# A change to a kernel

A Trainium2 kernel in raw Bass. Each change is traced through the code before it is run; then its result is given, and at the end why.

## The inputs

From the reference program:

~~~python
kernel_name = 'mk_flamingo_gated_d1_seqx_r4_5f485a'
~~~

The reference program's inputs, by name, type and shape:

~~~text
x: float32 [4, 512, 1024]
ctx_4096: float32 [4, 64, 1024]
g_xattn: float32 [1]
g_ffn: float32 [1]
L0_xattn_Wq: float32 [4096, 1024]
L0_xattn_Wk: float32 [1024, 1024]
L0_xattn_Wv: float32 [1024, 1024]
L0_xattn_Wd: float32 [1024, 4096]
L0_ffn_w_gate: float32 [512, 1024]
L0_ffn_s_wgate: float32 [512]
L0_ffn_w_up: float32 [512, 1024]
L0_ffn_s_wup: float32 [512]
L0_ffn_w_down: float32 [1024, 512]
L0_ffn_s_wdown: float32 [1024]
L0_ffn_inv_gate: float32 [1024]
L0_ffn_inv_up: float32 [1024]
L0_ffn_inv_inter: float32 [512]
~~~

## The kernel

This version passes the check below. Parts that the changes do not touch are left out, as marked.

~~~python
from contextlib import ExitStack
import numpy as np
import concourse.bass as bass
from concourse import mybir
F32 = mybir.dt.float32
F32R = mybir.dt.float32r
BF16 = mybir.dt.bfloat16
ACT = mybir.ActivationFunctionType
ALU = mybir.AluOpType
AX_X = mybir.AxisListType.X
P = 128
BATCH, SEQ, DIM = 4, 512, 1024
HEADS, KV_HEADS, HD, KEYS = 32, 8, 128, 64
FFN = 512
HALVES = 2
EC = DIM // P
FC = FFN // P
HTOK = BATCH * SEQ // HALVES
HTILES = HTOK // P
TILES = HALVES * HTILES
PTILES = SEQ // P
HKEYS = BATCH * KEYS // HALVES
PAIRS = HEADS // 2
GROUPS = KV_HEADS
HB = BATCH // HALVES
BT = SEQ // P
UPG = 2 * HB
UNITS = GROUPS * UPG
OPG = HB * 2 * BT
VPG = 8
WDS = 3
CH = 512
# ... lines 33 to 40 stand in the diff
QMAX = 127.0
LIMIT = 10.0
MASKED = -3.0e38
# ... lines 44 to 63 left out
def gated_block(nc, x, ctx_t, g_att, g_ffn, wq_t, wk_t, wv_t, wd_t, wg_t, wu_t, wo_t,
                s_gate, s_up, s_down, inv_gate, inv_up, inv_inter, consts, out):
    kv_dram = nc.dram_tensor("kv_scratch", (HALVES * GROUPS, P, 3, HKEYS), F32, kind="Internal").ap()
    x1_dram = nc.dram_tensor("x1_scratch", (TILES, P, DIM), F32, kind="Internal").ap()
    root = ExitStack()
    with root:
        def sem(name):
            return root.enter_context(nc.semaphore(name))
        def sb(stack, name, shape, dt):
            return stack.enter_context(nc.sbuf_tensor(name, [P] + shape, dt))
# ... lines 74 to 83 left out
        psum = root.enter_context(nc.psum_tensor("psum", [P, 8 * CH], F32))
        def bank(b, n=1):
# ... lines 86 to 98 left out
        with ExitStack() as s:
# ... lines 100 to 114 left out
            wd_hi = sb(s, "wd_hi", [WDS, CH], F32R)
            with ExitStack() as over:
                wd_raw = sb(over, "wd_raw", [WDS, CH], F32)
            wd_lo = sb(s, "wd_lo", [WDS, CH], F32R)
            rot = sb(s, "rot", [2, 2, CH], F32)
            red = sb(s, "red", [3, 2 * BT], F32)
            xn = sb(s, "xn", [DIM], F32)
# ... lines 122 to 130 stand in the diff
            ib = sb(s, "ib", [2, FFN], BF16)
            qi = sb(s, "qi", [2, FC, P], BF16)
            xi = sb(s, "xi", [2, FFN], F32)
            sb(s, "gap_a", [TO_XT - FAR], F32)
            xa = sb(s, "xa", [2, DIM], F32)
# ... lines 136 to 146 stand in the diff
            v_sd = sb(s, "v_sd", [DIM], F32)
# ... lines 148 to 154 stand in the diff
        eps_set, gate_done = sem("eps_set"), sem("gate_done")
        ctx_hi_done = sem("ctx_hi_done")
        ctx_lo_done = [sem("ctx_lo_done0"), sem("ctx_lo_done1")]
# ... lines 158 to 164 left out
        norm2_done = sem("norm2_done")
        xt_ps, xt_hi_done, xt_lo_done = sem("xt_ps"), sem("xt_hi_done"), sem("xt_lo_done")
        wq_in = [sem(f"wq_in{k}") for k in range(2)]
        wd_in = [sem(f"wd_in{k}") for k in range(WDS)]
# ... lines 169 to 171 left out
        qa_done, q_done = sem("qa_done"), sem("q_done")
        ropea_done, ropeb_done, rope_done = sem("ropea_done"), sem("ropeb_done"), sem("rope_done")
        s_done, mask_done, max_done, sub_done, exp_done = sem("s_done"), sem("mask_done"), sem("max_done"), sem("sub_done"), sem("exp_done")
        sum_done, rcp_done, share_done, p_done = sem("sum_done"), sem("rcp_done"), sem("share_done"), sem("p_done")
        pt_ps, pt_hi_done, pt_lo_done = sem("pt_ps"), sem("pt_hi_done"), sem("pt_lo_done")
        vw_ps, vw_hi_done, vw_lo_done = sem("vw_ps"), sem("vw_hi_done"), sem("vw_lo_done")
# ... lines 178 to 184 stand in the diff
        amax_done, imax_done = sem("amax_done"), sem("imax_done")
        scale_done, inv_done, rg_done, ru_done = sem("scale_done"), sem("inv_done"), sem("rg_done"), sem("ru_done")
        tg_ps, tu_ps, qg_done, qu_done = sem("tg_ps"), sem("tu_ps"), sem("qg_done"), sem("qu_done")
# ... lines 188 to 193 left out
        Q_BANK, S_BANK, T_BANK, O_BANK, V_BANK = 0, 2, 3, 4, 6
# ... lines 195 to 208 left out
            if t < 3:
                return rot[:, t - 1, :, :].rearrange("p a n -> p (a n)")
            return far[:, 2 * (t - 3), :]
# ... lines 212 to 218 stand in the diff
            def load_ctx(c):
                rows = slice(c * EC // 2, (c + 1) * EC // 2)
                sp.dma_start(ctx[:, rows, :], ctx_t[:, rows, :]).then_inc(ctx_in[c], 16)
            load_ctx(0)
            for b in range(KVB):
# ... lines 224 to 232 left out
                if b == 1:
                    sp.dma_start(gates[:, 0:1], g_att.partition_broadcast(P)).then_inc(gate_in, 16)
                    sp.dma_start(gates[:, 1:2], g_ffn.partition_broadcast(P)).then_inc(gate_in, 16)
                sp.dma_start(acc[:, b, :], x[b, :, :]).then_inc(x_in[b], 16)
            def load_wq(pair):
                dst = wq_raw[:, pair % 2, :].rearrange("p (c j h d) -> p c j h d", j=2, h=2, d=64)
                src = wq_t[pair % PAIRS, :, :].rearrange("p (c h j d) -> p c h j d", h=2, j=2, d=64)
                for h in range(2):
                    for j in range(2):
                        sp.dma_start(dst[:, :, j, h, :], src[:, :, h, j, :]).then_inc(wq_in[pair % 2], 16)
            def load_wd(v):
                g, n, p, hd = (v // VPG) % GROUPS, (v % VPG) // 4, (v // 2) % 2, v % 2
                k = 2 * n + hd
                sp.dma_start(wd_raw[:, v % WDS, :], wd_t[2 * g + p, :, k * CH:(k + 1) * CH]).then_inc(wd_in[v % WDS], 16)
# ... lines 247 to 249 left out
            def store(part, src):
                for h in range(HALVES):
                    sp.dma_start(kv_dram[h * GROUPS:(h + 1) * GROUPS, :, part, :].rearrange("g p k -> p g k"),
                                 src[:, :, h * HKEYS:(h + 1) * HKEYS]).then_inc(kv_store, 16)
# ... lines 254 to 264 left out
            def load_k(gg):
                for r in range(2):
                    for j in range(2):
                        src = kv_dram[gg, j * 64:(j + 1) * 64, 0, :].rearrange("p (b k) -> p b k", b=HB)
                        dst = kblk[r * 64:(r + 1) * 64, j, 1:3, :] if r else kblk[0:64, j, 0:4:3, :]
                        sp.dma_start(dst, src).then_inc(k_in, 16)
# ... lines 271 to 278 left out
            def next_values(gg):
                if gg < HALVES * GROUPS:
                    sp.wait_ge(vw_ps, VPG * gg)
                    load_v(gg)
            def store_rows(half, t):
                sp.wait_ge(o_done, (half * GROUPS + GROUPS - 1) * OPG + (t // BT) * 2 * BT + BT + t % BT + 1)
                sp.dma_start(x1_dram[half * HTILES + t, :, :], acc[:, t, :]).then_inc(x1_store[t], 16)
            load_k(0)
            load_v(0)
            for half in range(HALVES):
                for u in range(UNITS):
                    unit, gg = half * UNITS + u, half * GROUPS + u // UPG
                    if u % 2 == 0 and unit // 2 + 1 < HALVES * PAIRS:
                        if unit >= 2:
                            sp.wait_ge(q_done, unit)
# ... lines 294 to 310 left out
                    if u == 3 and half == 1:
                        for t in range(HTILES):
                            sp.wait_ge(x1_store[t], 16)
                            sp.wait_ge(part_done, TILES + t + 1)
                            sp.dma_start(acc[:, t, :], x[HTILES + t, :, :]).then_inc(x_in[t], 16)
                if half == 0:
                    sp.wait_ge(part_done, TILES)
# ... lines 318 to 320 left out
                    sp.wait_ge(s_done, UNITS)
# ... lines 322 to 324 left out
                    next_values(GROUPS)
                    sp.wait_ge(xt_ps, HTILES + 1)
                    sp.dma_start(xn[:, :], x[TILES - 1, :, :]).then_inc(xl_in[HTILES - 1], 16)
                    sp.wait_ge(o_ps, GROUPS * OPG - 2 * BT)
                    for t in range(3, HTILES - 1):
                        sp.dma_start(rows_of(1, t), x[HTILES + t, :, :]).then_inc(xl_in[t], 16)
                    for t in range(HTILES):
# ... lines 332 to 345 stand in the diff
                sp.wait_ge(x1_store[n % HTILES], 16 * (n // HTILES + 1))
                sp.dma_start(xa[:, n % 2, :], x1_dram[n, :, :]).then_inc(xa_in[n % 2], 16)
            def load_sum(n):
                if there(n - 2):
                    sp.wait_ge(sum2_done, n - 1)
                sp.dma_start(xb[:, n % 2, :], x1_dram[n, :, :]).then_inc(xb_in[n % 2], 16)
# ... lines 352 to 363 stand in the diff
            for k in range(4):
                sp.wait_ge(out_store[k], 16 * (TILES // 4))
        @block.tensor
        def _(pe):
            def three(dst, a_hi, a_lo, b_hi, b_lo, start, stop):
                pe.matmul(dst, a_hi, b_hi, start=start, stop=False)
                pe.matmul(dst, a_hi, b_lo, start=False, stop=False)
# ... lines 371 to 398 left out
            def turn_rows(half, t):
# ... lines 400 to 402 left out
                if half == 1 and t == 0:
                    pe.wait_ge(ropeb_done, UNITS)
                if half == 1 and t == BT:
                    pe.wait_ge(o_done, GROUPS * OPG)
                if half == 1 and t == BT + 1:
                    pe.wait_ge(vw_lo_done, 2 * GROUPS * VPG)
# ... lines 409 to 411 left out
            def queries(unit, part):
                half, b, pair, slot = unit // UNITS, unit % 2, unit // 2, (unit // 2) % 2
                j, c = part // 4, part % 4
                if j == 0 and c == 0:
                    if unit % UNITS < 2:
                        pe.wait_ge(xt_lo_done, half * HTILES + (b + 1) * BT)
# ... lines 418 to 428 left out
                if c == 3:
                    ins.then_inc(q_done if j else qa_done, 1)
            def score(unit):
# ... lines 432 to 442 left out
            def turn_probs(unit):
                pe.wait_ge(p_done, unit + 1)
                if unit:
                    pe.wait_ge(pt_lo_done, unit)
                for t in range(BT):
                    ins = pe.transpose(p_turned[:, t * P:(t + 1) * P], prob[:, 2 * t:2 * t + 2, :].rearrange("p a b -> p (a b)"), ident)
                ins.then_inc(pt_ps, 1)
            def values(gg, i):
                v, hd = gg * VPG + i, i % 2
                if i == 0:
                    pe.wait_ge(v_in, 32 * (gg + 1))
                pe.wait_ge(wd_lo_done, v + 1)
                if v >= 2:
                    pe.wait_ge(vw_lo_done, 2 * (v - 1))
                keys = slice(hd * KEYS, hd * KEYS + HKEYS)
                three(bank(V_BANK + i % 2), v_t[:, 0, keys], v_t[:, 1, keys], wd_hi[:, v % WDS, :], wd_lo[:, v % WDS, :],
                      True, True).then_inc(vw_ps, 1)
            def outputs(gg, c):
# ... lines 461 to 467 left out
                cols, dst = slice(n * CH, (n + 1) * CH), bank(O_BANK + c % 2)
# ... lines 469 to 474 left out
            def slot(half, u):
# ... lines 476 to 548 left out
                if kind == 3:
# ... lines 550 to 557 left out
                    if filled:
                        outputs(gg - 1, 15)
                    turn_probs(unit - 2)
                    queries(unit, 3)
                    score(unit - 1)
                    queries(unit, 4)
                    values(gg, 4)
                    queries(unit, 5)
# ... lines 566 to 603 stand in the diff
                pe.wait_ge(qg_done, n + 1)
                if there(n - 1):
                    pe.wait_ge(go_done, n)
                for ec in range(EC):
                    ins = pe.matmul(bank(4), qg[:, n % 2, ec, :], wg[:, ec, :], start=(ec == 0), stop=(ec == EC - 1))
                ins.then_inc(g_ps, 1)
            def up(n):
                if n == 0:
                    pe.wait_ge(fw_in[1], 16)
# ... lines 613 to 618 left out
            def down(n):
                if n == 0:
                    pe.wait_ge(fw_in[2], 16)
# ... lines 622 to 627 left out
            def turn_gate(n):
                pe.wait_ge(rg_done, n + 1)
                for ec in range(EC):
                    ins = pe.transpose(bank(0, 2)[:, ec * P:(ec + 1) * P], xg[:, n % 2, ec * P:(ec + 1) * P], ident)
                ins.then_inc(tg_ps, 1)
            def turn_up(n):
                pe.wait_ge(ru_done, n + 1)
                for ec in range(EC):
                    ins = pe.transpose(bank(2, 2)[:, ec * P:(ec + 1) * P], xu[:, n % 2, ec * P:(ec + 1) * P], ident)
                ins.then_inc(tu_ps, 1)
            def turn_inter(n):
                pe.wait_ge(ri_done, n + 1)
                if there(n - 1):
                    pe.wait_ge(r_done, n)
# ... lines 642 to 648 stand in the diff
                    gate(s - 1)
                    up(s - 1)
                if there(s):
                    turn_gate(s)
                if there(s - 2):
                    turn_inter(s - 2)
                if there(s):
                    turn_up(s)
        @block.scalar
        def _(act):
            def split_ctx(c):
                rows = slice(c * EC // 2, (c + 1) * EC // 2)
                act.wait_ge(ctx_in[c], 16)
                act.activation(ctx_hi[:, rows, :], ctx[:, rows, :], ACT.Copy).then_inc(ctx_hi_done, 1)
# ... lines 663 to 669 left out
            def split_wq(pair, k):
                cols = slice(k * CH, (k + 1) * CH)
                act.wait_ge(wq_in[pair % 2], 64 * (pair // 2 + 1))
                act.activation(wq_hi[:, pair % 2, cols], wq_raw[:, pair % 2, cols], ACT.Copy).then_inc(wq_hi_done, 1)
            def split_wd(v):
                if v < HALVES * GROUPS * VPG:
                    act.wait_ge(wd_in[v % WDS], 16 * (v // WDS + 1))
                    act.activation(wd_hi[:, v % WDS, :], wd_raw[:, v % WDS, :], ACT.Copy).then_inc(wd_hi_done, 1)
# ... lines 678 to 690 left out
            def root(n, half):
                act.wait_ge(stat_done, HTILES * n)
                act.activation(newton[:, 0, :], mv[:, half * HTILES:(half + 1) * HTILES, 1], ACT.Sqrt, bias=eps[:, 0:1]).then_inc(root_done, 1)
            root(1, 0)
            act.wait_ge(gate_in, 32)
            act.activation(gates[:, :], gates[:, :], ACT.Tanh).then_inc(gate_done, 1)
            def copy_rows(half, t):
                act.wait_ge(xt_ps, half * HTILES + t + 1)
                act.activation(xt_hi[:, :, t * P:(t + 1) * P],
                               turn_banks(half, t).rearrange("p (c n) -> p c n", c=EC), ACT.Copy).then_inc(xt_hi_done, 1)
            def copy_probs(unit):
                p, b, gg = (unit // HB) % 2, unit % HB, unit // UPG
                act.wait_ge(pt_ps, unit + 1)
                if gg >= 1:
                    act.wait_ge(o_ps, (gg - 1) * OPG + (b + 1) * 2 * BT)
                act.activation(pt_hi[:, p, b, :], p_turned, ACT.Copy).then_inc(pt_hi_done, 1)
            def copy_values(gg, i):
                n, p, hd = i // 4, (i // 2) % 2, i % 2
                act.wait_ge(vw_ps, gg * VPG + i + 1)
                if gg >= 1:
                    act.wait_ge(o_ps, (gg - 1) * OPG + (3 + n) * BT)
                cols = slice(n * CH, (n + 1) * CH)
                for bl in range(HB):
                    rows = slice(64 * ((hd + bl) % 2), 64 * ((hd + bl) % 2) + 64)
                    act.activation(vw_hi[rows, p, bl, cols], bank(V_BANK + i % 2)[rows, :], ACT.Copy).then_inc(vw_hi_done, 1)
            def exponential(unit):
                act.wait_ge(sub_done, unit + 1)
                act.activation(prob[:, :, :], prob[:, :, :], ACT.Exp, scale=SCALE).then_inc(exp_done, 1)
# ... lines 719 to 721 left out
            def slot(half, u):
# ... lines 723 to 754 left out
                if kind == 3:
# ... lines 756 to 761 left out
                    copy_probs(unit - 2)
                    next_wq(unit, 3)
                    split_wd(VPG * gg + 6)
                    exponential(unit - 1)
                    copy_values(gg, 4)
                    copy_values(gg, 5)
                if half == 0 and u == UNITS - 2:
# ... lines 769 to 797 stand in the diff
                    act.wait_ge(xg_done, n - 1)
                    act.wait_ge(xu_done, n - 1)
                if n == HTILES:
                    act.wait_ge(norm2_done, 2)
                act.activation(yb[:, n % 2, :], xa[:, n % 2, :], ACT.Identity, scale=rstd2[:, n:n + 1],
                               bias=shift2[:, n:n + 1]).then_inc(y_done, 1)
            def evacuate_gate(n):
                act.wait_ge(tg_ps, n + 1)
                act.activation(qg[:, n % 2, :, :].rearrange("p c n -> p (c n)"), bank(0, 2), ACT.Copy, bias=-MAGIC).then_inc(qg_done, 1)
            def evacuate_up(n):
                act.wait_ge(tu_ps, n + 1)
                act.activation(qu[:, n % 2, :, :].rearrange("p c n -> p (c n)"), bank(2, 2), ACT.Copy, bias=-MAGIC).then_inc(qu_done, 1)
# ... lines 810 to 812 left out
            def round_rows(n):
                act.wait_ge(inv_done, n + 1)
                act.activation(xg[:, n % 2, :], xg[:, n % 2, :], ACT.Copy, scale=sc[:, n % 2, 4:5], bias=MAGIC).then_inc(rg_done, 1)
                act.activation(xu[:, n % 2, :], xu[:, n % 2, :], ACT.Copy, scale=sc[:, n % 2, 5:6], bias=MAGIC).then_inc(ru_done, 1)
            def round_inter(n):
                act.wait_ge(iinv_done, n + 1)
                act.activation(xi[:, n % 2, :], xi[:, n % 2, :], ACT.Copy, scale=sc[:, n % 2, 7:8], bias=MAGIC).then_inc(ri_done, 1)
            def silu(n):
                act.wait_ge(go_done, n + 1)
# ... lines 822 to 830 stand in the diff
                    evacuate_gate(s - 1)
                    evacuate_up(s - 1)
                if there(s + 1):
                    rows(s + 1)
                if there(s):
                    round_rows(s)
                if there(s - 2):
# ... lines 838 to 843 stand in the diff
                pool.tensor_tensor(dst, full, hi.bitcast(F32), ALU.subtract).then_inc(done, 1)
            pool.wait_ge(ctx_hi_done, 2)
            lower(ctx_lo[:, EC // 2:, :], ctx[:, EC // 2:, :], ctx_hi[:, EC // 2:, :], ctx_lo_done[1])
            def split_wq(pair, k):
                cols = slice(k * CH, (k + 1) * CH)
                pool.wait_ge(wq_hi_done, 4 * pair + k + 1)
                lower(wq_lo[:, pair % 2, cols], wq_raw[:, pair % 2, cols], wq_hi[:, pair % 2, cols], wq_lo_done)
            def split_wd(v):
                if v < HALVES * GROUPS * VPG:
                    pool.wait_ge(wd_hi_done, v + 1)
                    lower(wd_lo[:, v % WDS, :], wd_raw[:, v % WDS, :], wd_hi[:, v % WDS, :], wd_lo_done)
# ... lines 855 to 857 left out
            def add_turned(unit):
                pool.wait_ge(ropeb_done, unit + 1)
                pool.tensor_tensor(rot[:, 0, :, :], rot[:, 0, :, :], rot[:, 1, :, :], ALU.add).then_inc(rope_done, 1)
            def slot(half, u):
# ... lines 862 to 870 left out
                if kind == 1:
# ... lines 872 to 874 left out
                    if unit > 1:
                        split_wd(VPG * gg + 1)
                        split_wd(VPG * gg + 2)
                if kind == 2:
# ... lines 879 to 884 stand in the diff
                    split_wd(VPG * gg + 4)
                    next_wq(unit, 2)
                    split_wd(VPG * gg + 5)
                    next_wq(unit, 3)
                    split_wd(VPG * gg + 6)
            for t in range(BT):
                split_wq(0, t)
                if t < WDS:
                    split_wd(t)
            for half in range(HALVES):
                for u in range(UNITS):
                    slot(half, u)
# ... lines 897 to 905 stand in the diff
                    pool.wait_ge(tu_ps, n - 1)
                pool.tensor_tensor(xu[:, n % 2, :], yb[:, n % 2, :], v_iu[:, :], ALU.mult).then_inc(xu_done, 1)
# ... lines 908 to 911 left out
            def scale_inter(n):
                pool.wait_ge(ib_done, n + 1)
                if there(n - 2):
                    pool.wait_ge(ti_ps, n - 1)
                pool.tensor_tensor(xi[:, n % 2, :], ib[:, n % 2, :], v_ii[:, :], ALU.mult).then_inc(xi_done, 1)
            def add_rows(n):
# ... lines 918 to 924 stand in the diff
                    scale_up(s)
                if there(s - 2):
# ... lines 927 to 929 left out
        def _(dve):
            dve.memset(eps[:, 0:1], EPS).then_inc(eps_set, 1)
            def lower(dst, full, hi, done):
                dve.tensor_tensor(dst, full, hi.bitcast(F32), ALU.subtract).then_inc(done, 1)
# ... lines 934 to 938 left out
            def kv_rows(m):
# ... lines 940 to 948 left out
                src, a, b = (v.rearrange("p (g d) -> p g d", g=2) for v in (bank(m % 2)[:, 0:KVC], kv_a[:, :], kv_b[:, :]))
                dve.tensor_tensor(a, src, kcos, ALU.mult).then_inc(small_done, 1)
                for d, e in ((slice(0, 64), slice(64, 128)), (slice(64, 128), slice(0, 64))):
                    dve.tensor_tensor(b[:, :, d], src[:, :, e], ksin[:, :, d], ALU.mult).then_inc(small_done, 1)
                small += 3
                dve.wait_ge(small_done, small)
                dve.tensor_tensor(kv_a[:, :], kv_a[:, :], kv_b[:, :], ALU.add).then_inc(kv_dve, 1)
# ... lines 956 to 965 left out
            def aggregate(half, parts):
                dve.wait_ge(part_done, parts)
                for t in range(half * HTILES, (half + 1) * HTILES):
                    dve.bn_aggr(mv[:, t, :], stat[:, 2 * t:2 * t + 2, :]).then_inc(stat_done, 1)
            def reciprocal_root(n, half, done):
# ... lines 971 to 976 left out
                dve.scalar_tensor_tensor(out=newton[:, 2, :], in0=mv[:, half * HTILES:(half + 1) * HTILES, 1], scalar=eps[:, 0:1],
                                         in1=newton[:, 2, :], op0=ALU.add, op1=ALU.mult).then_inc(small_done, 1)
                dve.wait_ge(small_done, small + 3)
                dve.tensor_scalar(newton[:, 2, :], newton[:, 2, :], -0.5, 1.5, ALU.mult, ALU.add).then_inc(small_done, 1)
# ... lines 981 to 984 left out
            def second_norm(n, half):
                reciprocal_root(n, half, rstd2)
                tiles = slice(half * HTILES, (half + 1) * HTILES)
                dve.scalar_tensor_tensor(out=shift2[:, tiles], in0=mv[:, tiles, 0], scalar=-1.0, in1=rstd2[:, tiles],
                                         op0=ALU.mult, op1=ALU.mult).then_inc(norm2_done, 1)
# ... lines 990 to 1008 left out
            def normalise(half, t):
                tile = half * HTILES + t
                if half == 0:
                    if t == HTILES - 1:
                        dve.wait_ge(xt_ps, 1)
                    src = acc[:, t, :]
                else:
                    dve.wait_ge(xl_in[t], 16)
                    src = rows_of(half, t)
                dve.tensor_scalar(rows_of(half, t), src, mv[:, tile, 0:1], rstd1[:, tile:tile + 1],
                                  ALU.subtract, ALU.mult).then_inc(xn_done, 1)
            def lower_rows(half, t):
                dve.wait_ge(xt_hi_done, half * HTILES + t + 1)
                lower(xt_lo[:, :, t * P:(t + 1) * P], turn_banks(half, t).rearrange("p (c n) -> p c n", c=EC),
                      xt_hi[:, :, t * P:(t + 1) * P], xt_lo_done)
# ... lines 1024 to 1029 left out
            def turn_second(unit):
                dve.wait_ge(q_done, unit + 1)
                if unit:
                    dve.wait_ge(rope_done, unit)
                dve.tensor_tensor(rot[:, 1, :, :], bank(Q_BANK + 1).unsqueeze(1).broadcast_to([P, 2, SEQ]),
                                  cst[:, C_ROPE:C_ROPE + 2 * SEQ].rearrange("p (a n) -> p a n", a=2), ALU.mult).then_inc(ropeb_done, 1)
            def softmax_a(unit):
# ... lines 1037 to 1048 left out
            def softmax_b(unit):
# ... lines 1050 to 1058 left out
            def lower_probs(unit):
                p, b = (unit // HB) % 2, unit % HB
                dve.wait_ge(pt_hi_done, unit + 1)
                lower(pt_lo[:, p, b, :], p_turned, pt_hi[:, p, b, :], pt_lo_done)
            def lower_values(gg, i):
                n, p, hd = i // 4, (i // 2) % 2, i % 2
                cols = slice(n * CH, (n + 1) * CH)
                for bl in range(HB):
                    rows = slice(64 * ((hd + bl) % 2), 64 * ((hd + bl) % 2) + 64)
                    dve.wait_ge(vw_hi_done, 2 * (gg * VPG + i) + bl + 1)
                    lower(vw_lo[rows, p, bl, cols], bank(V_BANK + i % 2)[rows, :], vw_hi[rows, p, bl, cols], vw_lo_done)
            def add(gg, c):
                b, n, t = c // (2 * BT), (c // BT) % 2, c % BT
                tile, cols = b * BT + t, slice(n * CH, (n + 1) * CH)
                dve.wait_ge(o_ps, gg * OPG + c + 1)
                if gg % GROUPS == 0 and n == 0:
                    dve.wait_ge(x_in[tile], 16 * (gg // GROUPS + 1))
                dve.tensor_tensor(acc[:, tile, cols], bank(O_BANK + c % 2), acc[:, tile, cols], ALU.add).then_inc(o_done, 1)
            def new_statistics(half, tiles):
                for t in tiles:
                    dve.wait_ge(o_done, (half * GROUPS + GROUPS - 1) * OPG + (t // BT) * 2 * BT + BT + t % BT + 1)
                    statistics(half * HTILES + t, acc[:, t, :])
            def slot(half, u):
# ... lines 1082 to 1150 left out
                if half == 0 and u == UNITS - 1:
                    reciprocal_root(2, 1, rstd1)
                if half == 1 and u == 1:
                    new_statistics(0, range(0, BT))
                if half == 1 and u == 2:
                    new_statistics(0, range(BT, HTILES))
# ... lines 1157 to 1213 stand in the diff
                dve.wait_ge(y_done, n + 1)
                if there(n - 2):
                    dve.wait_ge(tg_ps, n - 1)
                dve.tensor_tensor(xg[:, n % 2, :], yb[:, n % 2, :], v_ig[:, :], ALU.mult).then_inc(xg_done, 1)
# ... lines 1218 to 1222 left out
            def scales(n):
                k = n % 2
                dve.wait_ge(xu_done, n + 1)
                greatest(sc[:, k, 1:2], xu[:, k, :], amax_done)
                dve.wait_ge(amax_done, 2 * n + 2)
                dve.tensor_scalar(sc[:, k, 2:4], sc[:, k, 0:2], 1.0 / QMAX, 1e-8, ALU.mult, ALU.max).then_inc(scale_done, 1)
                dve.wait_ge(scale_done, n + 1)
                dve.reciprocal(sc[:, k, 4:6], sc[:, k, 2:4]).then_inc(inv_done, 1)
            def scale_of_inter(n):
                k = n % 2
                dve.wait_ge(imax_done, n + 1)
                dve.tensor_scalar(sc[:, k, 6:7], sc[:, k, 6:7], 1.0 / QMAX, 1e-8, ALU.mult, ALU.max).then_inc(iscale_done, 1)
                dve.wait_ge(iscale_done, n + 1)
                dve.reciprocal(sc[:, k, 7:8], sc[:, k, 6:7]).then_inc(iinv_done, 1)
                dve.tensor_tensor(gscale[:, k:k + 1], sc[:, k, 6:7], gates[:, 1:2], ALU.mult).then_inc(ogate_done, 1)
            def out_rows(n):
                dve.wait_ge(ogate_done, n + 1)
                if there(n - 4):
                    dve.wait_ge(out_store[n % 4], 16 * (n // 4))
                dve.wait_ge(dn_ps, n + 1)
                dve.scalar_tensor_tensor(out=result(n), in0=bank(6, 2), scalar=gscale[:, n % 2:n % 2 + 1], in1=v_sd[:, :],
                                         op0=ALU.mult, op1=ALU.mult).then_inc(r_done, 1)
# ... lines 1245 to 1251 stand in the diff
            def up_rows(n):
                k = n % 2
# ... lines 1254 to 1268 stand in the diff
                    greatest(sc[:, s % 2, 6:7], xi[:, s % 2, :], imax_done)
                if there(s - 3):
                    out_rows(s - 3)
                if there(s - 2):
                    scale_of_inter(s - 2)
# ... lines 1274 to 1279 stand in the diff
    from concourse.bass_utils import run_bass_kernel_spmd
    def rows(w, n):
        return np.ascontiguousarray(np.asarray(w).T.reshape(n, P, -1).transpose(1, 0, 2))
    a = {}
    a["x"] = np.ascontiguousarray(np.asarray(x).reshape(TILES, P, DIM))
    a["ctx_t"] = rows(np.asarray(ctx_4096).reshape(BATCH * KEYS, DIM), EC)
# ... lines 1286 to 1301 left out
~~~

## The check

Each version is built for the chip and then run in the instruction-level simulator with its race detector on. The run must end, and the outputs must be finite and agree with the reference within bounds. A version can fail by a data race, a semaphore race, a deadlock, NaN or inf, wrong values, a read of memory that it has not written, or a refusal by the build. The simulator fills memory that was never written with NaN and refuses most reads of bytes that still belong to an earlier tile.

## Change 1, to the kernel above

~~~diff
--- before.py
+++ after.py
@@ -33,8 +33,8 @@
 KVC = 256
 KVB = 2 * DIM // KVC
 TO_XT = 8 * CH + 8 * DIM + 4 * P + 2 * (HKEYS + KEYS) + CH
-FAR = 5 * DIM + 11 * FFN + FC * P
-NEAR = 7 * DIM + 18
+FAR = 6 * DIM + 10 * FFN
+NEAR = 14 * DIM + 3 * FFN + 24
 SCALE = floatSCALE = float(HD) ** -0.5
 EPS = 1e-5
 MAGIC = 12582912.0
@@ -122,9 +122,7 @@
             acc = sb(s, "acc", [HTILES, DIM], F32)
         with ExitStack() as s:
             xb = sb(s, "xb", [2, DIM], F32)
-            res = sb(s, "res", [2, DIM], F32)
-            qg = sb(s, "qg", [2, EC, P], BF16)
-            qu = sb(s, "qu", [2, EC, P], BF16)
+            res = sb(s, "res", [4, DIM], F32)
             go = sb(s, "go", [2, FFN], F32)
             uo = sb(s, "uo", [2, FFN], F32)
             sl = sb(s, "sl", [2, FFN], F32)
@@ -136,11 +134,10 @@
             yb = sb(s, "yb", [2, DIM], BF16)
             xg = sb(s, "xg", [2, DIM], F32)
             xu = sb(s, "xu", [2, DIM], F32)
+            qg = sb(s, "qg", [2, EC, P], BF16)
+            qu = sb(s, "qu", [2, EC, P], BF16)
             sc = sb(s, "sc", [2, 8], F32)
             gscale = sb(s, "gscale", [2], F32)
-            sb(s, "gap_b", [EC * HTOK - NEAR], F32)
-            wg = sb(s, "wg", [EC, FFN], BF16)
-            wu = sb(s, "wu", [EC, FFN], BF16)
             wo = sb(s, "wo", [FC, DIM], BF16)
             v_ig = sb(s, "v_ig", [DIM], F32)
             v_iu = sb(s, "v_iu", [DIM], F32)
@@ -148,7 +145,10 @@
             v_ii = sb(s, "v_ii", [FFN], F32)
             v_sg = sb(s, "v_sg", [FFN], F32)
             v_su = sb(s, "v_su", [FFN], F32)
-            res_far = sb(s, "res_far", [2, DIM], F32)
+            sb(s, "gap_b", [2 * EC * HTOK - NEAR], F32)
+            wg = sb(s, "wg", [EC, FFN], BF16)
+            sb(s, "gap_c", [EC * 256], F32)
+            wu = sb(s, "wu", [EC, FFN], BF16)
         cst_in, kcst_in, gate_in = sem("cst_in"), sem("kcst_in"), sem("gate_in")
         ctx_in = [sem("ctx_in0"), sem("ctx_in1")]
         kv_in = [sem("kv_in0"), sem("kv_in1")]
@@ -178,7 +178,7 @@
         o_ps, o_done = sem("o_ps"), sem("o_done")
         x1_store = [sem(f"x1_store{t}") for t in range(HTILES)]
         fw_in = [sem("fw_in0"), sem("fw_in1"), sem("fw_in2")]
-        fv_in, fs_in = sem("fv_in"), sem("fs_in")
+        fv_in, fs_in, fp_in = sem("fv_in"), sem("fs_in"), sem("fp_in")
         xa_in = [sem("xa_in0"), sem("xa_in1")]
         xb_in = [sem("xb_in0"), sem("xb_in1")]
         y_done, xg_done, xu_done = sem("y_done"), sem("xg_done"), sem("xu_done")
@@ -212,7 +212,7 @@
         def there(n):
             return 0 <= n < TILES
         def result(n):
-            return (res if n % 4 < 2 else res_far)[:, n % 2, :]
+            return res[:, n % 4, :]
         block = root.enter_context(nc.Block())
         @block.sync
         def _(sp):
@@ -332,14 +332,16 @@
                         store_rows(0, t)
             sp.wait_ge(q_done, HALVES * UNITS)
             sp.wait_ge(x1_store[0], 16)
+            sp.dma_start(xa[:, 0, :], x1_dram[0, :, :]).then_inc(xa_in[0], 16)
+            for dst, src in ((v_ig, inv_gate), (v_iu, inv_up)):
+                sp.dma_start(dst[:, :], src.partition_broadcast(P)).then_inc(fp_in, 16)
             sp.wait_ge(x1_store[1], 16)
-            for k in range(2):
-                sp.dma_start(xa[:, k, :], x1_dram[k, :, :]).then_inc(xa_in[k], 16)
-            for dst, src in ((v_ig, inv_gate), (v_iu, inv_up), (v_sd, s_down), (v_ii, inv_inter)):
-                sp.dma_start(dst[:, :], src.partition_broadcast(P)).then_inc(fv_in, 16)
+            sp.dma_start(xa[:, 1, :], x1_dram[1, :, :]).then_inc(xa_in[1], 16)
             for dst, src in ((v_sg, s_gate), (v_su, s_up)):
                 sp.dma_start(dst[:, :], src.partition_broadcast(P)).then_inc(fs_in, 16)
-            for t in range(HTILES):
+            for dst, src in ((v_ii, inv_inter), (v_sd, s_down)):
+                sp.dma_start(dst[:, :], src.partition_broadcast(P)).then_inc(fv_in, 16)
+            for t in range(BT):
                 store_rows(1, t)
             def load_rows(n):
                 sp.wait_ge(y_done, n - 1)
@@ -352,12 +354,16 @@
             def store_out(n):
                 sp.wait_ge(sum2_done, n + 1)
                 sp.dma_start(out[n, :, :], result(n)).then_inc(out_store[n % 4], 16)
-            for s in range(-1, TILES + 5):
+            load_rows(2)
+            load_rows(3)
+            for t in range(BT, HTILES):
+                store_rows(1, t)
+            for s in range(1, TILES + 5):
                 if there(s - 5):
                     store_out(s - 5)
                 if there(s - 3):
                     load_sum(s - 3)
-                if there(s + 3) and s + 3 >= 2:
+                if there(s + 3):
                     load_rows(s + 3)
             for k in range(2):
                 sp.wait_ge(xa_in[k], 16 * (TILES // 2))
@@ -566,38 +572,6 @@
                     queries(unit, 6)
                     values(gg, 5)
                     queries(unit, 7)
-            def last_outputs(half):
-                unit, gg = (half + 1) * UNITS, (half + 1) * GROUPS
-                turn_probs(unit - 2)
-                values(gg - 1, 6)
-                outputs(gg - 1, 0)
-                values(gg - 1, 7)
-                outputs(gg - 1, 1)
-                score(unit - 1)
-                outputs(gg - 1, 2)
-                if half == 0:
-                    turn_rows(1, 0)
-                for c in range(3, 6):
-                    outputs(gg - 1, c)
-                if half == 0:
-                    turn_rows(1, 1)
-                outputs(gg - 1, 6)
-                if half == 0:
-                    turn_rows(1, 2)
-                outputs(gg - 1, 7)
-                turn_probs(unit - 1)
-                for c in range(8, 13):
-                    outputs(gg - 1, c)
-                if half == 0:
-                    turn_rows(1, 3)
-                for c in range(13, 16):
-                    outputs(gg - 1, c)
-            for t in range(BT):
-                turn_rows(0, t)
-            for half in range(HALVES):
-                for u in range(UNITS):
-                    slot(half, u)
-                last_outputs(half)
             def gate(n):
                 if n == 0:
                     pe.wait_ge(fw_in[0], 16)
@@ -642,7 +616,45 @@
                 for c in range(FC):
                     ins = pe.transpose(bank(6)[:, c * P:(c + 1) * P], xi[:, n % 2, c * P:(c + 1) * P], ident)
                 ins.then_inc(ti_ps, 1)
-            for s in range(TILES + 4):
+            def last_outputs(half):
+                unit, gg = (half + 1) * UNITS, (half + 1) * GROUPS
+                turn_probs(unit - 2)
+                values(gg - 1, 6)
+                outputs(gg - 1, 0)
+                values(gg - 1, 7)
+                outputs(gg - 1, 1)
+                score(unit - 1)
+                outputs(gg - 1, 2)
+                if half == 0:
+                    turn_rows(1, 0)
+                for c in range(3, 6):
+                    outputs(gg - 1, c)
+                if half == 0:
+                    turn_rows(1, 1)
+                outputs(gg - 1, 6)
+                if half == 0:
+                    turn_rows(1, 2)
+                outputs(gg - 1, 7)
+                turn_probs(unit - 1)
+                if half == 1:
+                    turn_gate(0)
+                for c in range(8, 11):
+                    outputs(gg - 1, c)
+                if half == 1:
+                    turn_up(0)
+                for c in range(11, 13):
+                    outputs(gg - 1, c)
+                if half == 0:
+                    turn_rows(1, 3)
+                for c in range(13, 16):
+                    outputs(gg - 1, c)
+            for t in range(BT):
+                turn_rows(0, t)
+            for half in range(HALVES):
+                for u in range(UNITS):
+                    slot(half, u)
+                last_outputs(half)
+            for s in range(1, TILES + 4):
                 if there(s - 3):
                     down(s - 3)
                 if there(s - 1):
@@ -769,29 +781,6 @@
                     root(2, 1)
                 if half == 1 and u == 3:
                     root(3, 0)
-            def last_outputs(half):
-                unit, gg = (half + 1) * UNITS, (half + 1) * GROUPS
-                copy_probs(unit - 2)
-                copy_values(gg - 1, 6)
-                split_wd(VPG * gg - 1)
-                copy_values(gg - 1, 7)
-                exponential(unit - 1)
-                if half == 0:
-                    for t in range(3):
-                        copy_rows(1, t)
-                copy_probs(unit - 1)
-                if half == 0:
-                    copy_rows(1, 3)
-            for t in range(BT):
-                copy_rows(0, t)
-                split_wq(0, t)
-                if t < WDS:
-                    split_wd(t)
-            for half in range(HALVES):
-                for u in range(UNITS):
-                    slot(half, u)
-                last_outputs(half)
-            act.wait_ge(norm2_done, 1)
             def rows(n):
                 act.wait_ge(xa_in[n % 2], 16 * (n // 2 + 1))
                 if there(n - 2):
@@ -822,9 +811,36 @@
                 if there(n - 2):
                     act.wait_ge(it_done, n - 1)
                 act.activation(sl[:, n % 2, :], go[:, n % 2, :], ACT.Silu).then_inc(sl_done, 1)
-            rows(0)
-            root(4, 1)
-            for s in range(TILES + 3):
+            def last_outputs(half):
+                unit, gg = (half + 1) * UNITS, (half + 1) * GROUPS
+                copy_probs(unit - 2)
+                copy_values(gg - 1, 6)
+                split_wd(VPG * gg - 1)
+                copy_values(gg - 1, 7)
+                if half == 1:
+                    act.wait_ge(norm2_done, 1)
+                    rows(0)
+                exponential(unit - 1)
+                if half == 1:
+                    rows(1)
+                if half == 0:
+                    for t in range(3):
+                        copy_rows(1, t)
+                if half == 1:
+                    round_rows(0)
+                copy_probs(unit - 1)
+                if half == 0:
+                    copy_rows(1, 3)
+            for t in range(BT):
+                copy_rows(0, t)
+                split_wq(0, t)
+                if t < WDS:
+                    split_wd(t)
+            for half in range(HALVES):
+                for u in range(UNITS):
+                    slot(half, u)
+                last_outputs(half)
+            for s in range(1, TILES + 3):
                 if there(s - 3):
                     evacuate_inter(s - 3)
                 if there(s - 1):
@@ -838,6 +854,8 @@
                     round_inter(s - 2)
                 if there(s - 1):
                     silu(s - 1)
+                if s == 3:
+                    root(4, 1)
         @block.gpsimd
         def _(pool):
             def lower(dst, full, hi, done):
@@ -879,6 +897,10 @@
                     add_turned(unit - 1)
                     next_wq(unit, 0)
                     next_wq(unit, 1)
+                    if half == 1 and u == UNITS - 2:
+                        pool.wait_ge(q_done, unit)
+                        pool.dma_start(wg[:, :, :].rearrange("p c n -> p (c n)"), wg_t).then_inc(fw_in[0], 16)
+                        pool.dma_start(wu[:, :, :].rearrange("p c n -> p (c n)"), wu_t).then_inc(fw_in[1], 16)
                 if kind == 3:
                     split_wd(VPG * gg + 3)
                     add_turned(unit - 1)
@@ -897,9 +919,8 @@
                 add_turned((half + 1) * UNITS - 1)
                 split_wd((half + 1) * GROUPS * VPG - 1)
             pool.wait_ge(q_done, HALVES * UNITS)
-            for k, (dst, src) in enumerate(((wg, wg_t), (wu, wu_t), (wo, wo_t))):
-                pool.dma_start(dst[:, :, :].rearrange("p c n -> p (c n)"), src).then_inc(fw_in[k], 16)
-            pool.wait_ge(fv_in, 16 * 4)
+            pool.dma_start(wo[:, :, :].rearrange("p c n -> p (c n)"), wo_t).then_inc(fw_in[2], 16)
+            pool.wait_ge(fp_in, 32)
             def scale_up(n):
                 pool.wait_ge(y_done, n + 1)
                 if there(n - 2):
@@ -918,7 +939,10 @@
                 pool.wait_ge(r_done, n + 1)
                 pool.wait_ge(xb_in[n % 2], 16 * (n // 2 + 1))
                 pool.tensor_tensor(result(n), result(n), xb[:, n % 2, :], ALU.add).then_inc(sum2_done, 1)
-            for s in range(TILES + 5):
+            scale_up(0)
+            scale_up(1)
+            pool.wait_ge(fv_in, 32)
+            for s in range(2, TILES + 5):
                 if there(s - 5):
                     add_rows(s - 5)
                 if there(s):
@@ -1157,57 +1181,6 @@
                     aggregate(0, TILES + HTILES)
                 if half == 1 and u == UPG + 1:
                     second_norm(3, 0)
-            def last_outputs(half):
-                unit, gg = (half + 1) * UNITS, (half + 1) * GROUPS
-                turn_second(unit - 1)
-                lower_probs(unit - 2)
-                lower_values(gg - 1, 6)
-                add(gg - 1, 0)
-                lower_values(gg - 1, 7)
-                add(gg - 1, 1)
-                if half == 0:
-                    normalise(1, 0)
-                softmax_a(unit - 1)
-                add(gg - 1, 2)
-                if half == 0:
-                    lower_rows(1, 0)
-                add(gg - 1, 3)
-                add(gg - 1, 4)
-                softmax_b(unit - 1)
-                if half == 0:
-                    normalise(1, 1)
-                add(gg - 1, 5)
-                if half == 0:
-                    normalise(1, 2)
-                    lower_rows(1, 1)
-                add(gg - 1, 6)
-                if half == 0:
-                    lower_rows(1, 2)
-                add(gg - 1, 7)
-                lower_probs(unit - 1)
-                for c in range(8, 13):
-                    add(gg - 1, c)
-                    if half == 0 and c == 11:
-                        normalise(1, 3)
-                    if half == 1 and c < 12:
-                        new_statistics(1, [c - 8])
-                if half == 0:
-                    lower_rows(1, 3)
-                for c in range(13, 16):
-                    add(gg - 1, c)
-            dve.wait_ge(gate_done, 1)
-            for t in range(BT):
-                normalise(0, t)
-            for t in range(BT):
-                lower_rows(0, t)
-            for half in range(HALVES):
-                for u in range(UNITS):
-                    slot(half, u)
-                last_outputs(half)
-            new_statistics(1, range(BT, HTILES))
-            aggregate(1, 2 * TILES)
-            second_norm(4, 1)
-            dve.wait_ge(fv_in, 16 * 4)
             def greatest(top, src, done):
                 dve.tensor_reduce(top, src, AX_X, ALU.max, apply_absolute_value=True).then_inc(done, 1)
             def scale_gate(n):
@@ -1245,7 +1218,7 @@
             def gate_rows(n):
                 k = n % 2
                 if n == 0:
-                    dve.wait_ge(fs_in, 16 * 2)
+                    dve.wait_ge(fs_in, 32)
                 dve.wait_ge(g_ps, n + 1)
                 dve.scalar_tensor_tensor(out=go[:, k, :], in0=bank(4), scalar=sc[:, k, 2:3], in1=v_sg[:, :],
                                          op0=ALU.mult, op1=ALU.mult).then_inc(go_done, 1)
@@ -1254,15 +1227,70 @@
                 dve.wait_ge(u_ps, n + 1)
                 dve.scalar_tensor_tensor(out=uo[:, k, :], in0=bank(5), scalar=sc[:, k, 3:4], in1=v_su[:, :],
                                          op0=ALU.mult, op1=ALU.mult).then_inc(uo_done, 1)
-            for s in range(TILES + 4):
-                if there(s):
-                    scale_gate(s)
-                if there(s):
-                    dve.wait_ge(xg_done, s + 1)
-                    greatest(sc[:, s % 2, 0:1], xg[:, s % 2, :], amax_done)
+            def front(n):
+                scale_gate(n)
+                dve.wait_ge(xg_done, n + 1)
+                greatest(sc[:, n % 2, 0:1], xg[:, n % 2, :], amax_done)
+            def last_outputs(half):
+                unit, gg = (half + 1) * UNITS, (half + 1) * GROUPS
+                turn_second(unit - 1)
+                lower_probs(unit - 2)
+                lower_values(gg - 1, 6)
+                add(gg - 1, 0)
+                lower_values(gg - 1, 7)
+                add(gg - 1, 1)
+                if half == 0:
+                    normalise(1, 0)
+                softmax_a(unit - 1)
+                add(gg - 1, 2)
+                if half == 0:
+                    lower_rows(1, 0)
+                add(gg - 1, 3)
+                add(gg - 1, 4)
+                softmax_b(unit - 1)
+                if half == 0:
+                    normalise(1, 1)
+                add(gg - 1, 5)
+                if half == 1:
+                    dve.wait_ge(fp_in, 32)
+                    front(0)
+                if half == 0:
+                    normalise(1, 2)
+                    lower_rows(1, 1)
+                add(gg - 1, 6)
+                if half == 0:
+                    lower_rows(1, 2)
+                if half == 1:
+                    scales(0)
+                add(gg - 1, 7)
+                lower_probs(unit - 1)
+                for c in range(8, 13):
+                    add(gg - 1, c)
+                    if half == 0 and c == 11:
+                        normalise(1, 3)
+                if half == 1:
+                    front(1)
+                if half == 0:
+                    lower_rows(1, 3)
+                for c in range(13, 16):
+                    add(gg - 1, c)
+                if half == 1:
+                    scales(1)
+            dve.wait_ge(gate_done, 1)
+            for t in range(BT):
+                normalise(0, t)
+            for t in range(BT):
+                lower_rows(0, t)
+            for half in range(HALVES):
+                for u in range(UNITS):
+                    slot(half, u)
+                last_outputs(half)
+            for s in range(1, TILES + 4):
+                if there(s) and s >= 2:
+                    front(s)
                 if there(s - 2):
                     limit(s - 2)
-                if there(s):
+                if there(s) and s >= 2:
                     scales(s)
                 if there(s - 2):
                     dve.wait_ge(xi_done, s - 1)
@@ -1274,6 +1302,12 @@
                 if there(s - 1):
                     gate_rows(s - 1)
                     up_rows(s - 1)
+                if s < 3:
+                    new_statistics(1, range((s - 1) * BT, s * BT))
+                if s == 2:
+                    aggregate(1, 2 * TILES)
+                if s == 4:
+                    second_norm(4, 1)
 def kernel(x, ctx_4096, g_xattn, g_ffn, L0_xattn_Wq, L0_xattn_Wk, L0_xattn_Wv, L0_xattn_Wd, L0_ffn_w_gate, L0_ffn_s_wgate,
            L0_ffn_w_up, L0_ffn_s_wup, L0_ffn_w_down, L0_ffn_s_wdown, L0_ffn_inv_gate, L0_ffn_inv_up, L0_ffn_inv_inter):
     import concourse.bacc as bacc
~~~

### Trace

1. Hunks in order.
- FAR and NEAR are redefined.
- `res` becomes 4 slots and `res_far` goes. `qg`/`qu` move behind `xu`. `wg`/`wu` move behind `gap_b`, with `gap_c` between them.
- New semaphore `fp_in`; `result` indexes `n % 4`.
- SP: loads reordered, `load_rows(2)` and `load_rows(3)` hoisted, loop starts at 1.
- PE: `turn_gate(0)` (banks 0-1) and `turn_up(0)` (banks 2-3) enter `last_outputs(1)`; loop starts at 1.
- ACT: `rows(0)`, `rows(1)`, `round_rows(0)` enter `last_outputs(1)`; `root(4,1)` moves to s=3.
- Pool: `wg`/`wu` loads move to unit 62; `scale_up(0)` and `scale_up(1)` are hoisted; `fv_in` becomes 32.
- DVE: `front` and `scales` of tiles 0 and 1 enter `last_outputs(1)`; statistics move to s=1 and s=2, `second_norm(4,1)` to s=4.

2. Space. The first group is xb 2·1024, res 4·1024, go/uo/sl/xi 8·512, and ib and qi 512 words each: 6 DIM + 10 FFN = 11264 words = FAR. TO_XT is 4096+8192+512+384+512 = 13696, so `gap_a` = 2432. From `xa`: 2+1+2+2+1+1 = 9 DIM, `sc` and `gscale`, wo 2 DIM, three vectors 3 DIM, then 3 FFN. That is 14 DIM + 3 FFN plus 18 words; 24 fits 32-byte rounding of `gscale`. `gap_b` = 16384-15896 = 488, so `wg` begins 2·EC·HTOK words past `xa`, apparently at the wq buffers. The attention declarations are left out. `gap_c` of 2048 words equals one wq pair slot.

3. Is the early `wg`/`wu` load safe? At half 1, u=30 the unit is 62, and Pool waits `q_done` ≥ 62, so pair 30 (slot 0, units 60-61) has been consumed. Pair 31 sits in slot 1. `unit // 2 + 1 < HALVES * PAIRS` lets no pair 32 load into slot 0. On the slot layout that `gap_c` suggests, this closes.

4. Early FFN writes over xt: `xa`, `v_ig` and `v_iu` load only after `sp.wait_ge(q_done, HALVES * UNITS)`. `yb` is written after `xa_in`, and `xg`/`xu` after `y_done`, so both inherit that order. The `xb` load at s=3 follows `store_rows(1, 7)`, whose wait is 240+8+4+3+1 = 256, every add. Those writes are ordered.

5. Vectors. `fp_in` has two DMAs and waits of 32. DVE no longer waits for `fv_in` before reading `v_sd`. Pool waits `fv_in` 32 before `scale_inter(0)`, and DVE waits `xi_done` before `out_rows(0)`, which carries the order. `v_sg`/`v_su` keep their `fs_in` wait of 32.

6. Is there a cycle? ACT `rows(0)` needs `xa_in[0]`, hence `q_done` 64 from PE's slot 63, before `last_outputs`. DVE `front(0)` needs `y_done` 1. `scales(0)` needs `xu_done` 1 from Pool, whose tail needs `wd_hi_done` 128, and ACT issues that split before `rows(0)`. `round_rows(0)` then gets `inv_done` 1, PE `turn_gate(0)` gets `rg_done` 1, and `copy_probs(63)` follows on ACT while `turn_probs(63)` is already ahead on PE. `load_rows(2)` and `load_rows(3)` need `y_done` 1 and 2. No cycle shows.

7. Statistics. `aggregate` at DVE s=2 feeds `root(4, 1)` at ACT s=3 and `second_norm` at DVE s=4; the first use is `rows(8)` at ACT s=7 with `norm2_done` 2. `acc` is only read meanwhile. This chain holds.

8. PSUM banks 0-1: `turn_gate(0)` follows `score(63)`, which consumes the rotated queries, and DVE's `scales(0)` also follows `turn_second(63)`. Bank 2 was read in `softmax_a(63)`, before `scales(0)`. Bank 3: `turn_up(0)` waits `ru_done` 1, which ACT raises before `copy_probs(63)`. However, `outputs(15, 8)` uses batch 1's turned probabilities from unit 63, so PE must already hold `pt_lo_done` 64. That wait is in left-out lines, but the operand requires it. No fault is established here.

9. Banks 4-5. The old loop put `turn_gate(0)` after all attention work: DVE finished every add, new statistics and norm before `scale_gate(0)`, so `rg_done` and `qg_done` implied that banks 4 and 5 had been drained. What replaces that? `gate(0)` writes `bank(4)` after only
`pe.wait_ge(fw_in[0], 16)` and `pe.wait_ge(qg_done, n + 1)`; `there(-1)` is false, so there is no `go_done` wait.
- `fw_in[0]` comes from the DMA issued at unit 62.
- `qg_done` 1 comes from `evacuate_gate(0)`, first in ACT's s=1, right after `copy_probs(63)`. It waits `tg_ps` 1, raised before `outputs(15, 8)`.
Neither depends on a late DVE add.

10. The other side: `add(15, 14)` reads `bank(O_BANK + c % 2)` = bank 4, and `add(15, 15)` reads bank 5. PE's own reuse waits in `outputs` are left out; two alternating banks need c=15 to await only add 13 (`o_done` 254). The required order is add 14 (`o_done` 255) before `gate(0)`. PE's s=1 starts with `gate(0)`, since `there(-2)` is false. After issuing `outputs(15, 15)`, PE can start `gate(0)` into bank 4 while DVE still reads output 14's result or has not begun. PE queue order orders nothing against VectorE.

11. Can DVE block it indirectly? `front(1)` sits after add 12, but on ACT `scales(1)` feeds only `round_rows(1)`, later in ACT's s=1 than `evacuate_gate(0)`. `up(0)` likewise writes bank 5 (`up_rows` reads `bank(5)`) against add 15; its waits are partly left out. The printed `gate` alone is enough. By the Trainium skill's PSUM page, TensorE writing while VectorE reads one bank × quadrant raises a collision, and its rule is to semaphore-guard PSUM by bank × quadrant.

12. Weighing: layout, SBUF reuse, vector loads and the wait graph hold as far as printed. The first failure is the missing order between `add(15, 14)` reading bank 4 and `gate(0)` writing it, with bank 5 probably next. Overwritten sums might also give wrong values, but the unordered access comes first. The forecast is a data race on PSUM.

Verdict before the run: it fails with a data race (chance of passing: 7 in 100).

### Result

The version failed with a data race.

~~~text
PsumBankConflict: PSUM bank conflict (core 0): PE WRITE(psum) and the earlier DVE READ(psum) both use PSUM bank 4, partitions 0-31, and nothing orders them: the earlier instruction is DVE instruction #1337 and engine PE is only synchronized with DVE instructions through #1336.
Prior Instruction I-14621 : DVE TensorTensor wait:S[o_ps]>=255 out=[dt.float32@acc_set+6656:[[8192, 128], [1, 512]]] in=[dt.float32@psum_set+2048:[[4096, 128], [1, 512]], dt.float32@acc_set+6656:[[8192, 128], [1, 512]]] op=AluOpType.add  update:S[o_done]++1
Current Instruction I-8399 :  PE Matmult wait:S[qg_done]>=1 out=[dt.float32@psum_set+2048:[[4096, 128], [1, 512]]] in=[dt.bfloat16@wg_set:[[4096, 128], [1, 512]], dt.bfloat16@qg_set:[[2048, 128], [1, 128]]] start_tensor_calc=True stop_tensor_calc=False tile_size=(128, 128) tile_position=(0, 0) 
~~~

## Trying a fix

Steps 9 and 10 found it: PE's `Matmult` behind `qg_done` >= 1 is `gate(0)`; DVE #1337, behind `o_ps` >= 255, is `add(15, 14)` reading bank 4. `gate(0)` must wait for every add, which also protects bank 5 for `up(0)`.

~~~diff
--- before.py
+++ after.py
@@ -576,4 +576,5 @@
                 if n == 0:
                     pe.wait_ge(fw_in[0], 16)
+                    pe.wait_ge(o_done, HALVES * GROUPS * OPG)
                 pe.wait_ge(qg_done, n + 1)
                 if there(n - 1):
~~~

The count is 2·8·16 = 256, reached by `add(15, 15)`, so both output banks are drained before `gate(0)`, and `up(0)` follows on PE. All outputs are issued before the wait. The adds need `front(1)`, which rests on `rows(1)` and loads, not on `gate(0)`, so no cycle appears. The main risk is a later fault in the early layout, bank reuse or left-out waits that the first stop hid. Chance of passing: 88 in 100.

The patched version passed the check.

The run confirms that the wait orders the adds before `gate(0)`; the patched version was not run on a chip. The patch cures the fault. "must wait for every add" asks too much of `gate(0)`: bank 4 needs `o_done` 255. Waiting for 256 gives up the overlap of `gate(0)` with `add(15, 15)`. Another place for that last count is `up(0)`, beside its `fw_in[1]` wait. The wait's effect on bank 5 was not tested alone.

## Why change 1 failed

The rule, in the Trainium skill's PSUM page, is that two engines on one bank × quadrant need a semaphore between them. Before the change DVE issued `scale_gate(0)` after all the adds, and the chain that it began carried that order to PE. The page reports that such a pair, when it overlaps, raises `PSUM_COLLISION` and returns wrong reads, so a run on a chip can end with that error and wrong sums.

The trace in hindsight. Steps 9 and 10 decided it: the lost DVE order, then add 14 against `gate(0)` on bank 4. The counts hold on recount: FAR 11264, `gap_b` 488, store wait 256, `q_done` 62 with pair 30. Steps 2 and 3 guessed the slot layout; steps 8 and 10 rested on left-out waits (`pt_lo_done`, add 13). The message's limit at #1336 fits the step 10 guess. The patched version differs from the failing one only by the wait, so the simulator found no fault in the layout, the early weight loads, banks 0 to 3 or the wait graph. The likely bank 5 fault of steps 11 and 12 is absent there, because `up(0)` follows the wait in PE's queue.

To carry over. When a phase's first stages are hoisted above the previous phase's tail, list what each old semaphore chain implied about that tail. For every PSUM bank the two phases share, find the wait, direct or through a chain of semaphores, that proves the last access by another engine done before the new phase's first write to that bank.
